# A change to a kernel

A Trainium2 kernel in raw Bass. Each change is traced through the code before it is run; then its result is given, and at the end why.

## The inputs

From the reference program:

~~~python
kernel_name = 'mk_perceiver_d2_seqx_r4_52f1ef'
~~~

The reference program's inputs, by name, type and shape:

~~~text
x: float32 [8, 64, 256]
ctx_1024: float32 [8, 1024, 256]
mask_BxSxS2_bk0: bool [8, 64, 1024]
L0_xattn_Wq: float32 [256, 256]
L0_xattn_Wkv: float32 [512, 256]
L0_xattn_Wo: float32 [256, 256]
L0_xattn_nbias: float32 [1]
L0_attn_W_B: float32 [256, 256]
L0_attn_b_B: float32 [256]
L0_attn_W_C: float32 [256, 256]
L0_attn_b_C: float32 [256]
L0_attn_W_dt1: float32 [256, 64]
L0_attn_b_dt1: float32 [64]
L0_attn_W_dt2: float32 [64, 256]
L0_attn_b_dt2: float32 [256]
L0_attn_omega_base: float32 [256]
L0_attn_D: float32 [256]
L0_attn_W_out: float32 [256, 256]
L0_attn_b_out: float32 [256]
L0_ffn_q_w: float32 [256, 256]
L0_ffn_q_b: float32 [256]
L0_ffn_k_w: float32 [256, 128]
L0_ffn_k_b: float32 [128]
L0_ffn_v_w: float32 [256, 128]
L0_ffn_v_b: float32 [128]
L0_ffn_o_w: float32 [256, 256]
L0_ffn_o_b: float32 [256]
L0_ffn_router_w: float32 [256, 8]
L0_ffn_router_b: float32 [8]
L0_ffn_w1: float32 [8, 256, 512]
L0_ffn_b1: float32 [8, 512]
L0_ffn_w2: float32 [8, 512, 256]
L0_ffn_b2: float32 [8, 256]
L1_xattn_w_q: float32 [256, 1024]
L1_xattn_w_k: float32 [256, 1024]
L1_xattn_w_v: float32 [256, 1024]
L1_xattn_w_o: float32 [1024, 256]
L1_attn_Wq: float32 [256, 512]
L1_attn_bq: float32 [512]
L1_attn_Wk: float32 [256, 512]
L1_attn_bk: float32 [512]
L1_attn_Wv: float32 [256, 512]
L1_attn_bv: float32 [512]
L1_attn_Wo: float32 [512, 256]
L1_attn_bo: float32 [256]
L1_attn_alpha: float32 [8, 64]
L1_attn_aug_param: float32 [1, 8, 64]
L1_attn_ln_scale: float32 [256]
L1_attn_ln_bias: float32 [256]
L1_ffn_Wg: float32 [256, 8]
L1_ffn_bg: float32 [8]
L1_ffn_W1: float32 [8, 256, 1024]
L1_ffn_b1: float32 [8, 1024]
L1_ffn_W2: float32 [8, 1024, 256]
L1_ffn_b2: float32 [8, 256]
~~~

## The kernel

This version passes the check below. Parts that the changes do not touch are left out, as marked.

~~~python
import concourse.bass as bass
from concourse import mybir
from contextlib import ExitStack
F32 = mybir.dt.float32
F32R = mybir.dt.float32r
BF16 = mybir.dt.bfloat16
U8 = mybir.dt.uint8
ALU = mybir.AluOpType
ACT = mybir.ActivationFunctionType
AX = mybir.AxisListType.X
P = 128
B, T, D = 8, 64, 256
NT = B * T
TT = NT // P
DC = D // P
S = 1024
# ... lines 17 to 35 left out
    def step(ins, wait=True):
        count[0] += 1
        ins.then_inc(sem, 1)
        if wait:
            engine.wait_ge(sem, count[0])
    return step
class Core:
# ... lines 43 to 47 left out
        self.ident = self.sb("ident", [P, P])
# ... lines 49 to 68 left out
    def warm(self, bank, count):
        for _ in range(count):
            self.nc.tensor.matmul(self.bank(bank)[:, 0:P], self.ident[:], self.ident[:], start=True, stop=True)
# ... lines 72 to 119 left out
    def tensor(self, eng, warm=12):
# ... lines 121 to 129 left out
def product3(nc, out, a, b, start, stop, skip=False):
    for n, (i, j) in enumerate(((0, 0), (0, 1), (1, 0))):
        last = nc.tensor.matmul(out, a[i], b[j], start=start and n == 0, stop=stop and n == 2,
                                skip_group_check=skip)
    return last
def xattn0(core, x_d, ctxT_d, maskT_d, wqT_d, wkvT_d, woT_d, nbias_d):
    nc = core.nc
    H, HD = 16, 16
    HC = P // HD
    RT, HR = 4, 2
    NU, NP = 4, 4
# ... lines 141 to 143 left out
    with ExitStack() as ctx:
# ... lines 145 to 169 left out
        x_in, wkv_in, w_in, const = sem("x_in"), sem("wkv_in"), sem("w_in"), sem("const")
# ... lines 171 to 180 left out
        o_ready, y_psum, x_out = sem("o_ready"), sem("y_psum"), sem("x_out")
        norm = Norm(core, "a")
        ident, x = core.ident, core.x
# ... lines 184 to 209 left out
        def _(pool):
# ... lines 211 to 216 left out
            step(g.affine_select(out=headmask[:], in_=headmask[:], compare_op=ALU.is_ge, fill=0.0,
                                 base=0, pattern=[[-HD, HC]], channel_multiplier=1))
            step(g.affine_select(out=headmask[:], in_=headmask[:], compare_op=ALU.is_ge, fill=0.0,
                                 base=HD - 1, pattern=[[HD, HC]], channel_multiplier=-1))
# ... lines 221 to 229 left out
        def _(act):
            A = nc.scalar
# ... lines 232 to 308 left out
        def _(dve):
# ... lines 310 to 320 left out
            def clamp(n):
# ... lines 322 to 327 left out
                side = slice(256 * (n % 2), 256 * (n % 2) + 256)
# ... lines 329 to 370 left out
        def _(pe):
            t = nc.tensor
            w2 = (wkv_hi, wkv_lo)
# ... lines 374 to 393 left out
            def scores(n):
# ... lines 395 to 400 left out
                for c in range(DC):
                    first = 256 * (n % 2) + P * c
                    for r in range(RT):
                        rows = slice(32 * r, 32 * r + 32)
# ... lines 405 to 488 left out
def memory0(core, a):
# ... lines 490 to 494 left out
    with ExitStack() as ctx:
# ... lines 496 to 510 left out
        phi, k, sn, cs, half = wide("phi"), wide("k"), wide("sn"), wide("cs"), wide("half")
        content, cr, ci, mr, mi = wide("content"), wide("cr"), wide("ci"), wide("mr"), wide("mi")
        base = sb("base", [P, TT, D])
        w_in, const, pool_step, dve_step = sem("w_in"), sem("const"), sem("pool_step"), sem("dve_step")
# ... lines 515 to 519 left out
        ret_ready, y_psum, base_ready, x_out = sem("ret_ready"), sem("y_psum"), sem("base_ready"), sem("x_out")
# ... lines 521 to 658 left out
class Gate:
# ... lines 660 to 670 left out
        self.inn, self.const = sem("in"), sem("const")
# ... lines 672 to 682 left out
        V = self.c.nc.vector
# ... lines 684 to 703 left out
        last = V.scalar_tensor_tensor(w[:], self.rank[:], float(self.top), p[:], ALU.is_lt, ALU.mult)
# ... lines 705 to 713 left out
    def scalar(self, act):
        A = self.c.nc.scalar
# ... lines 716 to 725 left out
class Experts:
    LAG, RH, RG = 2, 4, 4
    def __init__(self, core, ctx, tag, gate, hidden, func, in_ready, in_count):
        self.c, self.tag, self.gate, self.func = core, tag, gate, func
        self.F, self.NF = hidden, hidden // P
        self.in_ready, self.in_count = in_ready, in_count
        sb = lambda name, shape, dt=F32: core.sb(tag + name, shape, dt, ctx)
        NF, HF = self.NF, self.NF // 2
        self.HF = HF
        self.w1 = [sb(f"_w1_{i}", [P, DC, HF * P]) for i in range(2)]
        self.w2 = [sb(f"_w2_{i}", [P, HF, D]) for i in range(2)]
        self.w1p = [[sb(f"_w1_{i}_{n}", [P, DC, HF * P], F32R) for n in ("hi", "lo")] for i in range(2)]
        self.w2p = [[sb(f"_w2_{i}_{n}", [P, HF, D], F32R) for n in ("hi", "lo")] for i in range(2)]
        self.b1, self.b2 = sb("_b1", [P, E, NF]), sb("_b2", [E, D])
# ... lines 740 to 743 left out
        self.b_in = sem("b_in")
# ... lines 745 to 748 left out
        self.h_psum, self.h_ready, self.h_hi, self.h_lo = sem("h_psum"), sem("h_ready"), sem("h_hi"), sem("h_lo")
# ... lines 750 to 754 left out
    def load(self, sp, e, i, w1_d, w2_d):
        rows = self.HF * P
        one = slice(e, e + 1) if isinstance(e, int) else bass.ds(e, 1)
# ... lines 758 to 794 left out
    def high(self, act, e, i):
        raw, (hi, _) = self.parts()[i]
        NF, HF = self.NF, self.HF
# ... lines 798 to 800 left out
        self.c.nc.scalar.copy(hi[:], raw[:]).then_inc(self.hi[i], 1)
# ... lines 802 to 804 left out
    def scalar(self, act, inT):
        A, NF = self.c.nc.scalar, self.NF
        def body(e):
            for f in range(NF):
# ... lines 809 to 812 left out
                A.activation(self.h[:, f % self.RH, :], self.c.bank(f % 4), self.func,
                             bias=bias).then_inc(self.h_ready, 1)
                act.wait_ge(self.h_ready, n + 1)
                self.wait_slot(act, self.y, e, f, self.RG)
                A.copy(self.hp[0][:, f % self.RG, :], self.h[:, f % self.RH, :]).then_inc(self.h_hi, 1)
# ... lines 818 to 822 left out
        A.copy(self.inp[0][:], inT[:]).then_inc(self.in_hi, 1)
        self.gate.scalar(act)
        act.wait_ge(self.b_in, 32)
        each(act, E, body)
        act.wait_ge(self.gate.wT_psum, 1)
        A.copy(self.gate.wT[:], self.c.bank(0)[0:E, :]).then_inc(self.gate.wT_ready, 1)
    def vector(self, dve, step, inT):
        V, x = self.c.nc.vector, self.c.x
        def low(e, f):
            dve.wait_ge(self.h_hi, self.NF * e + f + 1)
            V.tensor_tensor(self.hp[1][:, f % self.RG, :], self.h[:, f % self.RH, :],
                            self.hp[0][:, f % self.RG, :].bitcast(F32), ALU.subtract).then_inc(self.h_lo, 1)
# ... lines 835 to 847 left out
        V.tensor_tensor(self.inp[1][:], inT[:], self.inp[0][:].bitcast(F32), ALU.subtract).then_inc(self.in_lo, 1)
# ... lines 849 to 858 left out
    def tensor(self, pe):
        t, NF, HF = self.c.nc.tensor, self.NF, self.HF
        def first(e, f):
# ... lines 862 to 864 left out
            self.wait_slot(pe, self.h_ready, e, f, 4)
# ... lines 866 to 893 left out
        pe.wait_ge(self.h_ready, NF * E)
# ... lines 895 to 908 left out
        self.rw, self.rb, self.w1, self.b1, self.w2, self.b2 = weights
# ... lines 910 to 945 left out
def ffn0(core, a):
    nc = core.nc
    H, HD = 16, 8
    HP = H // 2
    with ExitStack() as ctx:
# ... lines 951 to 957 left out
        with ExitStack() as inner:
# ... lines 959 to 970 left out
            w_in, const, pool_step, dve_step = sem("w_in"), sem("const"), sem("pool_step"), sem("dve_step")
# ... lines 972 to 980 left out
            def _(sp):
# ... lines 982 to 987 left out
                sp.dma_start(bv[:], a["L0_ffn_v_b"].partition_broadcast(P)).then_inc(w_in, 16)
# ... lines 989 to 991 left out
            def _(pool):
                step = stepper(pool, pool_step)
                step(nc.gpsimd.memset(headmask[:], 1.0))
                step(nc.gpsimd.affine_select(out=headmask[:], in_=headmask[:], compare_op=ALU.is_ge, fill=0.0,
                                             base=0, pattern=[[-HD, H]], channel_multiplier=1))
                nc.gpsimd.affine_select(out=headmask[:], in_=headmask[:], compare_op=ALU.is_ge, fill=0.0,
                                        base=HD - 1, pattern=[[HD, H]], channel_multiplier=-1
                                        ).then_inc(const, 1)
                nc.gpsimd.memset(vd[:], 0.0).then_inc(const, 1)
                pool.wait_ge(const, 2)
# ... lines 1002 to 1009 left out
            def _(act):
# ... lines 1011 to 1015 left out
                act.wait_ge(const, 2)
                act.wait_ge(v_psum, 1)
                vp = core.ps[2][:].rearrange("p (b h g d) -> p b h g d", b=B, h=HP, g=2)
                for g in range(2):
                    half = slice(T * g, T * g + T)
                    nc.scalar.copy(vd[half, :, :, g, :], vp[half, :, :, g, :]).then_inc(vd_ready, 1)
                for j in range(TT):
# ... lines 1023 to 1028 left out
                    nc.scalar.copy(pT[:, j % 2, :], core.ps[2][:]).then_inc(pT_ready, 1)
                act.wait_ge(oT_psum, 1)
                nc.scalar.copy(aoT[:], core.bank(7)).then_inc(oT_ready, 1)
# ... lines 1032 to 1036 left out
            def _(dve):
# ... lines 1038 to 1041 left out
                dve.wait_ge(const, 2)
# ... lines 1043 to 1046 left out
                for j in range(TT + 1):
                    if j < TT:
# ... lines 1049 to 1053 left out
                        V.tensor_tensor(pr[:, j % 2, :, :], sp, bc(mx[:, j, :], 2, T),
                                        ALU.subtract).then_inc(s_shifted, 1)
# ... lines 1056 to 1128 left out
def xattn1(core, a):
    nc = core.nc
    H, HD = 16, 64
# ... lines 1132 to 1134 left out
    with ExitStack() as ctx:
# ... lines 1136 to 1140 left out
        HALF = HP // 2
# ... lines 1142 to 1148 left out
        def one(v, b):
            return v[b, :, :] if isinstance(b, int) else v[bass.ds(b, 1), :, :].rearrange("o p f -> (o p) f")
        def load_features(sp, b):
            sp.dma_start(rawT[:], one(a["ctxT"], b).rearrange("(c p) k -> p c k", p=P)).then_inc(t_in, 16)
        def load_keys(sp, b):
            sp.dma_start(raw[:], one(a["ctx"], b).rearrange("(k p) d -> p k d", p=P)).then_inc(n_in, 16)
        def queries_of(b, half):
            cols = slice(HALF * P * half, HALF * P * (half + 1))
            return qc[:, :, b, cols] if isinstance(b, int) else \
                qc[:, :, bass.ds(b, 1), cols].rearrange("p c o n -> p c (o n)")
        def act_queries(b, half):
            cols = slice(HALF * P * half, HALF * P * (half + 1))
            nc.scalar.copy(qb[0][:, :, cols], queries_of(b, half)).then_inc(qb_hi, 1)
        def dve_queries(dve, b, half):
            cols = slice(HALF * P * half, HALF * P * (half + 1))
            dve.wait_ge(qb_hi, 2 * b + half + 1)
            nc.vector.tensor_tensor(qb[1][:, :, cols], queries_of(b, half), qb[0][:, :, cols].bitcast(F32),
                                    ALU.subtract).then_inc(qb_lo, 1)
        def pool_features(pool, b):
            for i in range(4):
                c, cols = i // 2, slice(S // 2 * (i % 2), S // 2 * (i % 2 + 1))
                pool.wait_ge(t_hi, 2 * b + c + 1)
                nc.gpsimd.tensor_tensor(cT[1][:, c, cols], rawT[:, c, cols], cT[0][:, c, cols].bitcast(F32),
                                        ALU.subtract).then_inc(t_lo, 1)
# ... lines 1173 to 1199 left out
        with ExitStack() as inner:
# ... lines 1201 to 1209 left out
            NB = 4
# ... lines 1211 to 1218 left out
            def _(pool):
                for i in range(2):
                    pool.wait_ge(wk_hi, i + 1)
                    ps = slice(HALF * i, HALF * (i + 1))
                    nc.gpsimd.tensor_tensor(wk2[1][:, ps, :], wk[:, ps, :], wk2[0][:, ps, :].bitcast(F32),
                                            ALU.subtract).then_inc(wk_lo, 1)
# ... lines 1225 to 1229 left out
            def _(act):
                def high(p):
                    act.wait_ge(q_psum, p + 1)
                    nc.scalar.copy(q2[0][:, p, :], core.bank(2 + p % 2)).then_inc(q_hi, 1)
# ... lines 1234 to 1238 left out
                for p in range(HP):
                    high(p)
                    if p < 2:
                        act.wait_ge(wk_in, 16)
                        ps = slice(HALF * p, HALF * (p + 1))
                        nc.scalar.copy(wk2[0][:, ps, :], wk[:, ps, :]).then_inc(wk_hi, 1)
                    elif p < 4:
                        act.wait_ge(t_in, 16)
                        nc.scalar.copy(cT[0][:, p - 2, :], rawT[:, p - 2, :]).then_inc(t_hi, 1)
                for half in range(2):
# ... lines 1249 to 1252 left out
                    act.wait_ge(c_act, HP * (half + 1))
                    act.wait_ge(c_dve, HP * (half + 1))
                    act_queries(0, half)
            @block.vector
            def _(dve):
                norm.vector(dve, stepper(dve, dve_step))
                for p in range(HP):
                    dve.wait_ge(q_hi, p + 1)
                    nc.vector.tensor_tensor(q2[1][:, p, :], core.bank(2 + p % 2), q2[0][:, p, :].bitcast(F32),
                                            ALU.subtract).then_inc(q_lo, 1)
                for half in range(2):
# ... lines 1264 to 1271 left out
                    dve.wait_ge(c_dve, HP * (half + 1))
                    dve_queries(dve, 0, half)
            @block.tensor
            def _(pe):
                def unit(u):
                    h, c = u // DC, u % DC
                    pe.wait_ge(q_lo, h // 2 + 1)
                    if u >= NB:
                        pe.wait_ge(c_dve if u % 2 else c_act, (u - NB) // 2 + 1)
                    rows = slice(HD * (h % 2), HD * (h % 2) + HD)
                    product3(nc, core.bank(4 + u % NB), [w[rows, h // 2, c * P:(c + 1) * P] for w in wk2],
                             [q[rows, h // 2, :] for q in q2], True, True).then_inc(c_psum, 1)
# ... lines 1284 to 1300 left out
        with ExitStack() as inner:
# ... lines 1302 to 1321 left out
            def _(pool):
                def keys(b):
                    for i in range(4):
                        ks = slice(KT // 4 * i, KT // 4 * (i + 1))
                        pool.wait_ge(n_hi, 2 * b + i // 2 + 1)
                        nc.gpsimd.tensor_tensor(cN[1][:, ks, :], raw[:, ks, :], cN[0][:, ks, :].bitcast(F32),
                                                ALU.subtract).then_inc(n_lo, 1)
# ... lines 1329 to 1333 left out
            def _(act):
                def context_features(b):
                    act.wait_ge(t_in, 16 * b + 16)
                    wait_if_positive(act, s_psum, HP * b)
                    for c in range(DC):
                        nc.scalar.copy(cT[0][:, c, :], rawT[:, c, :]).then_inc(t_hi, 1)
                def context_keys(b):
                    act.wait_ge(n_in, 16 * b + 16)
                    wait_if_positive(act, o_psum, HP * b)
                    for i in range(2):
                        ks = slice(KT // 2 * i, KT // 2 * (i + 1))
                        nc.scalar.copy(cN[0][:, ks, :], raw[:, ks, :]).then_inc(n_hi, 1)
# ... lines 1346 to 1388 left out
            def _(dve):
                def low(b, p):
                    dve.wait_ge(pT_hi, HP * b + p + 1)
                    g = (p // 2) % 2
                    cols = slice(P * (p % 2), P * (p % 2) + P)
                    nc.vector.tensor_tensor(pT[1][:, g, :, cols], core.ps[2][:].rearrange("p (k n) -> p k n", n=P),
                                            pT[0][:, g, :, cols].bitcast(F32), ALU.subtract).then_inc(pT_lo, 1)
# ... lines 1396 to 1448 left out
        with ExitStack() as inner:
# ... lines 1450 to 1452 left out
            v_psum, oT_act, oT_dve, y_psum, x_out = (sem("v_psum"), sem("oT_act"), sem("oT_dve"), sem("y_psum"),
# ... lines 1454 to 1456 left out
            def _(act):
                for p in range(0, HP, 2):
                    act.wait_ge(v_psum, p + 1)
                    nc.scalar.copy(oT[:, p, :], core.bank(p % 4)).then_inc(oT_act, 1)
            @block.vector
            def _(dve):
# ... lines 1463 to 1465 left out
                for j in range(2):
                    dve.wait_ge(y_psum, j + 1)
# ... lines 1468 to 1471 left out
            def _(pe):
# ... lines 1473 to 1486 left out
                for j in range(TT):
# ... lines 1488 to 1491 left out
                    if j % 2:
                        last.then_inc(y_psum, 1)
def attn1(core, a, mixture):
    nc = core.nc
    H, HD = 8, 64
    HC = H * HD // P
# ... lines 1498 to 1500 left out
    with ExitStack() as ctx:
# ... lines 1502 to 1514 left out
        at, mx, sm = sb("at", [P, TT, H]), sb("mx", [P, TT]), sb("sm", [P, TT])
        atT = sb("atT", [H, NT])
        y = sb("y", [P, TT, D])
        w_in, const, pool_step, dve_step = sem("w_in"), sem("const"), sem("pool_step"), sem("dve_step")
# ... lines 1519 to 1527 left out
        y_psum, out_ready, x_out, rest_ready = sem("y_psum"), sem("out_ready"), sem("x_out"), sem("rest_ready")
# ... lines 1529 to 1531 left out
        def _(sp):
# ... lines 1533 to 1540 left out
            for dst, src in ((bo, "bo"), (lns, "ln_scale"), (lnb, "ln_bias")):
                sp.dma_start(dst[:], a["L1_attn_" + src].partition_broadcast(P)).then_inc(end_in, 16)
# ... lines 1543 to 1545 left out
        def _(pool):
# ... lines 1547 to 1549 left out
            g.memset(carry[:].rearrange("p (b t) -> p b t", t=T)[:, :, 0:1], 0.0).then_inc(const, 1)
            step(g.memset(sel[:], 1.0))
            step(g.affine_select(out=sel[:], in_=sel[:], compare_op=ALU.is_ge, fill=0.0, base=0,
                                 pattern=[[2 * HD, HC], [-HD, H]], channel_multiplier=1))
            g.affine_select(out=sel[:], in_=sel[:], compare_op=ALU.is_ge, fill=0.0, base=HD - 1,
                            pattern=[[-2 * HD, HC], [HD, H]], channel_multiplier=-1).then_inc(const, 1)
            step(g.memset(selT[:], 1.0))
            step(g.affine_select(out=selT[:], in_=selT[:], compare_op=ALU.is_ge, fill=0.0, base=0,
                                 pattern=[[2 * HD, HC], [1, P]], channel_multiplier=-HD))
            g.affine_select(out=selT[:], in_=selT[:], compare_op=ALU.is_ge, fill=0.0, base=HD - 1,
                            pattern=[[-2 * HD, HC], [-1, P]], channel_multiplier=HD).then_inc(const, 1)
            pool.wait_ge(decay_ready, 1)
            pool.wait_ge(const, 1)
# ... lines 1563 to 1574 left out
        def _(act):
            A = nc.scalar
            norm.scalar(act)
            act.wait_ge(w_in, WEIGHTS)
            A.activation(decay[:], alpha[:], ACT.Sigmoid).then_inc(decay_ready, 1)
            for c in range(HC):
                act.wait_ge(q_psum, c + 1)
                A.activation(q[:, c, :], core.bank(2 + c % 2), ACT.Identity, bias=bq[:, c:c + 1]).then_inc(q_ready, 1)
            for c in range(HC):
                act.wait_ge(q_ready, c + 1)
                A.activation(sig[:, c, :], q[:, c, :], ACT.Sigmoid, scale=aug[:, c:c + 1]).then_inc(sig_ready, 1)
            for c in range(HC):
                if c == HC // 2:
                    act.wait_ge(shifted, 1)
                    A.activation(at[:], at[:], ACT.Exp, scale=HD ** -0.5).then_inc(exp_ready, 1)
                act.wait_ge(v_psum, c + 1)
                A.activation(v[:, c, :], core.bank(6 + c % 2), ACT.Identity, bias=bv[:, c:c + 1]).then_inc(v_ready, 1)
            act.wait_ge(atT_psum, 1)
            A.copy(atT[:], core.bank(1)[0:H, :]).then_inc(atT_ready, 1)
            norm2.scalar_std(act)
        @block.vector
        def _(dve):
# ... lines 1597 to 1610 left out
            V.tensor_tensor(at[:], lg, bc(mx[:], 2, H), ALU.subtract).then_inc(shifted, 1)
            dve.wait_ge(exp_ready, 1)
            step(V.reduce_sum(sm[:], at[:], AX))
            step(V.reciprocal(sm[:], sm[:]))
            V.tensor_tensor(at[:], at[:], bc(sm[:], 2, H), ALU.mult).then_inc(at_ready, 1)
# ... lines 1616 to 1625 left out
            for j in range(TT):
                dve.wait_ge(y_psum, j + 1)
# ... lines 1628 to 1634 left out
        def _(pe):
# ... lines 1636 to 1652 left out
            pe.wait_ge(const, 3)
# ... lines 1654 to 1661 left out
            for j in range(TT):
                last = t.transpose(core.bank(1)[0:H, j * P:(j + 1) * P], at[:, j, :], core.ident[:])
# ... lines 1664 to 1668 left out
            for c in range(HC):
                pe.wait_ge(o_ready, c + 1)
                for j in range(TT):
                    last = t.matmul(core.bank(Y_BANKS[j])[:, 0:D], prod[:, c, j * P:(j + 1) * P], wo[:, c, :],
                                    start=c == 0, stop=c == HC - 1, skip_group_check=True)
                    if c == HC - 1:
                        last.then_inc(y_psum, 1)
class Routed:
    RING = 8
    EARLY = 6
    BS = 64
    def __init__(self, core, ctx, tag, weights, norm, out_d):
        self.c, self.tag, self.norm, self.out_d = core, tag, norm, out_d
        self.rw_d, self.rb_d, self.w1_d, self.b1_d, self.w2_d, self.b2_d = weights
        self.F = 8 * P
        self.NF = self.F // P
        self.EXTRA = (NT - 1) // self.BS
        self.NB = E + self.EXTRA
        self.NP = (self.NB + 1) // 2
        self.NG = (self.NP + 1) // 2
        sb = lambda name, shape, dt=F32: core.sb(tag + name, shape, dt, ctx)
        self.w1 = [sb(f"_w1_{i}", [P, DC, self.F]) for i in range(self.EARLY)]
        self.w2 = [sb(f"_w2_{i}", [P, self.NF, D]) for i in range(self.EARLY)]
        self.b1 = [sb(f"_b1_{i}", [P, self.F]) for i in range(self.EARLY // 2 - 1)]
        self.rw, self.rb = sb("_gate_w", [P, DC, E]), sb("_gate_b", [P, E])
        self.slots = sb("_slots", [P, 2 * P * self.NG])
        self.rows = sb("_rows", [P, self.NP])
        self.order, self.first = sb("_order", [P, E]), sb("_first", [P, E])
        self.steps, self.index = sb("_steps", [P, self.EXTRA]), sb("_index", [P, self.EXTRA])
        self.tri, self.one = sb("_tri", [P, P], BF16), sb("_one", [P, P], BF16)
        self.eye, self.ones = sb("_eye", [P, P], BF16), sb("_ones", [P, P])
        sem = lambda name: core.sem(tag + "_" + name)
        self.gate_in, self.b_in, self.const = sem("gate_in"), sem("b_in"), sem("const")
        self.pool_step = sem("pool_step")
        self.w1_in = [sem(f"w1_{i}_in") for i in range(self.RING)]
        self.w2_in = [sem(f"w2_{i}_in") for i in range(self.RING)]
        self.b1_in = [sem(f"b1_{i}_in") for i in range(self.RING // 2)]
    def load_w1(self, sp, k, e):
        one = slice(e, e + 1) if isinstance(e, int) else bass.ds(e, 1)
        i = k % self.RING
        sp.dma_start(self.w1[i][:], self.w1_d[one, :, :].rearrange("o (c p) f -> (o p) c f", p=P)
                     ).then_inc(self.w1_in[i], 16)
    def load_w2(self, sp, k, e):
        one = slice(e, e + 1) if isinstance(e, int) else bass.ds(e, 1)
        i = k % self.RING
        sp.dma_start(self.w2[i][:], self.w2_d[one, :, :].rearrange("o (f p) d -> (o p) f d", p=P)
                     ).then_inc(self.w2_in[i], 16)
    def load_b1(self, sp, k, e):
# ... lines 1717 to 1722 stand in the diff
    def blocks(self, p):
        return [k for k in (2 * p, 2 * p + 1) if k < self.NB]
    def prepare_sync(self, sp):
        sp.dma_start(self.rw[:], self.rw_d.rearrange("(c p) e -> p c e", p=P)).then_inc(self.gate_in, 16)
        sp.dma_start(self.rb[:], self.rb_d.partition_broadcast(P)).then_inc(self.gate_in, 16)
        for k in range(self.EARLY):
            self.load_w1(sp, k, k)
            if k < self.EARLY - 2:
                self.load_b1(sp, k, k)
            self.load_w2(sp, k, k)
    CONSTANTS = 10
    def prepare_gpsimd(self, pool):
        g = self.c.nc.gpsimd
# ... lines 1736 to 1742 stand in the diff
        g.iota(self.index[:], [[1, self.EXTRA]], base=0, channel_multiplier=0, **exact).then_inc(self.const, 1)
        g.memset(self.one[:], 1.0).then_inc(self.const, 1)
        g.memset(self.ones[:], 1.0).then_inc(self.const, 1)
        step(g.memset(self.tri[:], 1.0))
        g.affine_select(out=self.tri[:], in_=self.tri[:], compare_op=ALU.is_gt, fill=0.0, base=0,
                        pattern=[[1, P]], channel_multiplier=-1).then_inc(self.const, 1)
# ... lines 1749 to 1761 stand in the diff
            late = range(self.EARLY, RING)
            self.w1 += [sb(f"_w1_{i}", [P, DC, self.F]) for i in late]
            self.w2 += [sb(f"_w2_{i}", [P, NF, D]) for i in late]
            self.b1 += [sb(f"_b1_{i}", [P, self.F]) for i in range(len(self.b1), RP)]
            self.b2 = sb("_b2", [E, D])
            xs = [sb("_x_" + n, [P, TT, D], F32R) for n in ("hi", "lo")]
            lg, ex = sb("_lg", [P, TT, E]), sb("_ex", [P, TT, E])
            mx, sm, top = sb("_mx", [P, TT]), sb("_sm", [P, TT]), sb("_top", [P, TT])
            cand, best = sb("_cand", [P, TT, E]), sb("_best", [P, TT])
            mine = sb("_mine", [P, TT, E], BF16)
            mineT = sb("_mineT", [E, NT])
# ... lines 1773 to 1779 left out
            permT = [sb(f"_permT{i}", [P, NT], F32R) for i in range(2)]
# ... lines 1781 to 1783 left out
            hT = [sb(f"_hT{i}", [P, 4, P]) for i in range(2)]
# ... lines 1785 to 1788 left out
            counts, mineT_psum, mineT_ready = sem("counts"), sem("mineT_psum"), sem("mineT_ready")
# ... lines 1790 to 1793 left out
            h_ready, hT_psum, hT_ready, y_psum = sem("h_ready"), sem("hT_psum"), sem("hT_ready"), sem("y_psum")
            y_hi, y_lo, placed = sem("y_hi"), sem("y_lo"), sem("placed")
            x_out, stored = sem("x_out"), sem("stored")
            gather_bank, y_bank, route_bank = core.bank(0), core.bank(1), core.bank(7)
            h_bank = lambda n: core.bank(2 + n % 2)
            hT_bank = lambda n: core.bank(4 if n % 2 == 0 else 7)
            acc = lambda j: core.bank(5 + j // 2)[:, D * (j % 2):D * (j % 2) + D]
            block = ctx.enter_context(nc.Block())
            @block.sync
            def _(sp):
                def reload(p, experts):
                    sp.wait_ge(h_psum, 2 * (p - RP + 1))
                    for k, e in zip(self.blocks(p), experts):
                        self.load_w1(sp, k, e)
                    sp.wait_ge(h_biased, 2 * (p - RP + 1))
                    for k, e in zip(self.blocks(p), experts):
                        self.load_b1(sp, k, e)
                    sp.wait_ge(y_psum, 2 * (p - RP + 1))
                    for k, e in zip(self.blocks(p), experts):
                        self.load_w2(sp, k, e)
                sp.dma_start(self.b2[:], self.b2_d).then_inc(self.b_in, 16)
                for k in range(self.EARLY - 2, RING):
# ... lines 1816 to 1822 left out
                for p in range(E // 2, NP):
                    reload(p, chosen[2 * p - E:2 * p - E + 2])
                rows = self.out_d.rearrange("(j p) d -> p j d", p=P)
                for i in range(2):
                    sp.wait_ge(x_out, 2 * i + 2)
                    sp.dma_start(rows[:, 2 * i:2 * i + 2, :], x[:, 2 * i:2 * i + 2, :]).then_inc(stored, 16)
                sp.wait_ge(stored, 32)
            @block.scalar
            def _(act):
                A = nc.scalar
                norm.scalar(act)
                act.wait_ge(norm.xn, TT)
                A.copy(xs[0][:], xn[:]).then_inc(xs_hi, 1)
                act.wait_ge(shifted, 1)
                A.activation(ex[:], lg[:], ACT.Exp).then_inc(exped, 1)
                act.wait_ge(mineT_psum, 1)
                A.copy(mineT[:], y_bank[0:E, :]).then_inc(mineT_ready, 1)
                act.wait_ge(row_psum, 1)
                A.copy(slotrow[:], route_bank).then_inc(row_ready, 1)
                def turned(n):
# ... lines 1843 to 1866 stand in the diff
                step = stepper(dve, dve_step)
                norm.vector(dve, step)
                dve.wait_ge(xs_hi, 1)
                V.tensor_tensor(xs[1][:], xn[:], xs[0][:].bitcast(F32), ALU.subtract).then_inc(xs_lo, 1)
                dve.wait_ge(self.const, self.CONSTANTS)
                dve.wait_ge(self.gate_in, 32)
                dve.wait_ge(logits, 1)
                by_expert = lambda cols: route_bank[:, cols].rearrange("p (j e) -> p j e", e=E)
                step(V.tensor_tensor(lg[:], by_expert(slice(0, TT * E)), bc(self.rb[:], 1, TT), ALU.add))
                step(V.reduce_max(mx[:], lg[:], AX))
                V.tensor_tensor(lg[:], lg[:], bc(mx[:], 2, E), ALU.subtract).then_inc(shifted, 1)
# ... lines 1878 to 1883 left out
                rank, total = by_expert(slice(32, 64)), route_bank[:, 64:64 + E]
# ... lines 1885 to 1887 left out
                step(V.tensor_tensor(first_x[:], last_x[:], extra[:], ALU.subtract))
                step(V.scalar_tensor_tensor(jump[:], first_x[:], float(BS), self.first[:], ALU.mult, ALU.add))
                step(V.scalar_tensor_tensor(over[:], rank, float(BS), bc(jump[:], 1, TT), ALU.is_ge, ALU.mult))
# ... lines 1891 to 1894 left out
                step(V.tensor_scalar(best[:], best[:], float(BS), float(E * BS), ALU.mult, ALU.add))
                step(V.tensor_tensor(slot[:], best[:], place[:], ALU.add))
                def gather_map(g):
                    if g >= 2:
                        dve.wait_ge(g_psum, g - 1)
                    for j in range(TT):
                        V.tensor_scalar(perm[g % 2][:, j, :], self.slots[:, 2 * P * g:2 * P * g + 2 * P],
                                        slot[:, j:j + 1], None, ALU.is_equal).then_inc(perm_ready, 1)
                def gathered(g):
                    dve.wait_ge(g_psum, g + 1)
                    if g >= 2:
                        dve.wait_ge(h_psum, 4 * (g - 1))
                    V.tensor_copy(xg[g % 2][:], gather_bank.rearrange("p (c n) -> p c n", c=DC)).then_inc(xg_ready, 1)
                def scatter_map(k):
                    if k >= 2:
                        dve.wait_ge(placed, k - 1)
                    V.tensor_scalar(permT[k % 2][:], slotrow[:], self.rows[:, k:k + 1], None,
                                    ALU.is_equal).then_inc(permT_ready, 1)
                gather_map(0)
# ... lines 1914 to 1921 stand in the diff
                dve.wait_ge(exped, 1)
                step(V.reduce_sum(sm[:], ex[:], AX), False)
# ... lines 1924 to 1948 stand in the diff
                        biased(n)
                    if n % 4 == 1 and n // 4 + 1 < NG:
                        gathered(n // 4 + 1)
                    if n % 4 == 2 and n // 4 + 2 < NG:
                        gather_map(n // 4 + 2)
                    if n % 2 == 1 and 1 <= n // 2 < NP:
                        scatter_map(n // 2)
                dve.wait_ge(placed, NP)
                for j in range(TT):
                    V.scalar_tensor_tensor(x[:, j, :], acc(j), top[:, j:j + 1], x[:, j, :], ALU.mult,
                                           ALU.add).then_inc(x_out, 1)
            @block.tensor
            def _(pe):
# ... lines 1962 to 1969 left out
                pe.wait_ge(self.const, self.CONSTANTS)
                pe.wait_ge(mine_ready, 1)
                for j in range(TT):
                    for i in range(j + 1):
                        t.matmul(route_bank[:, 32 + j * E:32 + (j + 1) * E], self.tri[:] if i == j else self.one[:],
                                 mine[:, i, :], start=i == 0, stop=i == j)
                for i in range(TT):
                    last = t.matmul(route_bank[:, 64:64 + E], self.one[:], mine[:, i, :], start=i == 0,
                                    stop=i == TT - 1)
                last.then_inc(counts, 1)
# ... lines 1980 to 1986 stand in the diff
                        pe.wait_ge(xg_ready, g)
                    for c in range(DC):
                        for j in range(TT):
                            for i in range(2):
                                last = t.matmul(gather_bank[:, 2 * P * c:2 * P * c + 2 * P],
                                                xs[i][:, j, c * P:(c + 1) * P], perm[g % 2][:, j, :],
                                                start=j == 0 and i == 0, stop=j == TT - 1 and i == 1)
                    last.then_inc(g_psum, 1)
                def hidden(n):
                    p, i = n // 2, n % 2
                    if i == 0:
                        pe.wait_ge(xg_ready, p // 2 + 1)
                        for k in self.blocks(p):
                            pe.wait_ge(self.w1_in[k % RING], 16 * (k // RING) + 16)
# ... lines 2001 to 2010 stand in the diff
                    pe.wait_ge(h_ready, n + 1)
                    if n == 1:
# ... lines 2013 to 2022 stand in the diff
                    pe.wait_ge(hT_ready, n + 1)
                    if i == 0:
                        for k in self.blocks(p):
                            pe.wait_ge(self.w2_in[k % RING], 16 * (k // RING) + 16)
# ... lines 2027 to 2046 stand in the diff
                pe.wait_ge(diag_ready, TT)
# ... lines 2048 to 2059 stand in the diff
                        turn(n - 1)
                    if 2 <= n <= NCH + 1:
# ... lines 2062 to 2067 stand in the diff
    with ExitStack() as ctx:
        norm = Norm(core, "j")
        mixture = Routed(core, ctx, "k", [a["L1_ffn_" + n] for n in ("Wg", "bg", "W1", "b1", "W2", "b2")], norm, out)
        attn1(core, a, mixture)
        mixture.run()
def program(nc, a, out):
    with ExitStack() as ctx:
        core = Core(nc, ctx)
        xattn0(core, a["x"], a["ctxT"], a["maskT"], a["L0_xattn_Wq"], a["L0_xattn_Wkv"], a["L0_xattn_Wo"],
# ... lines 2077 to 2112 left out
~~~

## The check

Each version is built for the chip and then run in the instruction-level simulator with its race detector on. The run must end, and the outputs must be finite and agree with the reference within bounds. A version can fail by a data race, a semaphore race, a deadlock, NaN or inf, wrong values, a read of memory that it has not written, or a refusal by the build. The simulator fills memory that was never written with NaN and refuses most reads of bytes that still belong to an earlier tile.

## Change 1, to the kernel above

~~~diff
--- before.py
+++ after.py
@@ -1717,6 +1717,13 @@
         one = slice(e, e + 1) if isinstance(e, int) else bass.ds(e, 1)
         p, first = k // 2, self.BS * (k % 2)
         i = p % (self.RING // 2)
+        if k == self.NB - 1:
+            for half in range(2):
+                cols = slice(self.F // 2 * half, self.F // 2 * (half + 1))
+                sp.dma_start(self.b1[i][self.BS * half:self.BS * (half + 1), 0:self.F // 2],
+                             self.b1_d[one, cols].rearrange("o f -> (o f)").partition_broadcast(self.BS)
+                             ).then_inc(self.b1_in[i], 16)
+            return
         sp.dma_start(self.b1[i][first:first + self.BS, :],
                      self.b1_d[one, :].rearrange("o f -> (o f)").partition_broadcast(self.BS)
                      ).then_inc(self.b1_in[i], 16)
@@ -1736,7 +1743,7 @@
         step = stepper(pool, self.pool_step)
         exact = dict(allow_small_or_imprecise_dtypes=True)
         g.iota(self.slots[:], [[1, 2 * P * self.NG]], base=0, channel_multiplier=0, **exact).then_inc(self.const, 1)
-        g.iota(self.rows[:], [[P, self.NP]], base=0, channel_multiplier=1, **exact).then_inc(self.const, 1)
+        step(g.iota(self.rows[:], [[P, self.NP]], base=0, channel_multiplier=1, **exact))
         g.iota(self.order[:], [[1, E]], base=-E, channel_multiplier=0, **exact).then_inc(self.const, 1)
         g.iota(self.first[:], [[-self.BS, E]], base=(E - 1) * self.BS, channel_multiplier=0, **exact).then_inc(self.const, 1)
         g.iota(self.steps[:], [[self.BS, self.EXTRA]], base=self.BS, channel_multiplier=0, **exact).then_inc(self.const, 1)
@@ -1749,13 +1756,17 @@
         step(g.memset(self.eye[:], 0.0))
         g.affine_select(out=self.eye[:], in_=self.eye[:], compare_op=ALU.not_equal, fill=1.0, base=0,
                         pattern=[[-1, P]], channel_multiplier=1).then_inc(self.const, 1)
+        last = self.NP - 1
+        pool.wait_ge(self.const, self.CONSTANTS - 1)
+        g.iota(self.rows[self.BS:P, last:last + 1], [[0, 1]], base=P * last, channel_multiplier=1,
+               **exact).then_inc(self.const, 1)
     def run(self):
         core, nc, norm, tag = self.c, self.c.nc, self.norm, self.tag
         x, xn, xnT = core.x, core.xn, core.xnT
         NP, NG, NF, RING, EXTRA, BS = self.NP, self.NG, self.NF, self.RING, self.EXTRA, self.BS
-        NCH = 2 * NP
+        NCH = 2 * NP - 1
         RP = RING // 2
-        rows_of = lambda p: BS * len(self.blocks(p))
+        alone = lambda p: p == NP - 1
         with ExitStack() as ctx:
             sb = lambda name, shape, dt=F32: core.sb(tag + name, shape, dt, ctx)
             sem = lambda name: core.sem(tag + "_" + name)
@@ -1843,24 +1854,20 @@
                     act.wait_ge(hT_psum, n + 1)
                     if n >= 2:
                         act.wait_ge(y_psum, n - 1)
-                    rows = rows_of(n // 2)
-                    A.copy(hT[n % 2][:, :, 0:rows],
-                           hT_bank(n)[:, 0:4 * rows].rearrange("p (f n) -> p f n", f=4)).then_inc(hT_ready, 1)
+                    A.copy(hT[n % 2][:], hT_bank(n).rearrange("p (f n) -> p f n", f=4)).then_inc(hT_ready, 1)
                 def high(p):
-                    act.wait_ge(y_psum, 2 * p + 2)
+                    act.wait_ge(y_psum, min(2 * p + 2, NCH))
                     if p >= 2:
                         act.wait_ge(placed, p - 1)
-                    rows = rows_of(p)
-                    A.copy(y[p % 2][0][0:rows, :], y_bank[0:rows, 0:D]).then_inc(y_hi, 1)
-                for n in range(NCH + 3):
+                    A.copy(y[p % 2][0][:], y_bank[:, 0:D]).then_inc(y_hi, 1)
+                for n in range(NCH + 4):
                     if n >= 4 and n % 2 == 0:
                         high((n - 4) // 2)
                     if 1 <= n <= NCH:
                         turned(n - 1)
                     if n < NCH:
                         act.wait_ge(h_biased, n + 1)
-                        rows = rows_of(n // 2)
-                        A.activation(h[n % 2][0:rows, :], h[n % 2][0:rows, :], ACT.Silu).then_inc(h_ready, 1)
+                        A.activation(h[n % 2][:], h[n % 2][:], ACT.Silu).then_inc(h_ready, 1)
             @block.vector
             def _(dve):
                 V = nc.vector
@@ -1914,8 +1921,6 @@
                 for j in range(TT):
                     V.tensor_scalar(diag[:, j, :], core.ident[:], slot[:, j:j + 1], None,
                                     ALU.mult).then_inc(diag_ready, 1)
-                gathered(0)
-                gather_map(1)
                 step(V.tensor_tensor(before[:], bc(last_x[:], 1, EXTRA), bc(self.index[:], 2, E), ALU.is_le))
                 step(V.reduce_sum(owner[:], before[:], AX))
                 V.tensor_scalar(expert[:], owner[:], float(E - 1), None, ALU.min).then_inc(expert_ready, 1)
@@ -1924,25 +1929,24 @@
                 step(V.reduce_max(top[:], ex[:], AX))
                 step(V.reciprocal(sm[:], sm[:]))
                 step(V.tensor_tensor(top[:], top[:], sm[:], ALU.mult))
+                gathered(0)
+                gather_map(1)
                 dve.wait_ge(row_ready, 1)
                 scatter_map(0)
                 def biased(n):
                     p, i = n // 2, n % 2
                     dve.wait_ge(h_psum, n + 1)
                     if i == 0:
-                        dve.wait_ge(self.b1_in[p % RP], 32 * (p // RP) + 16 * len(self.blocks(p)))
+                        dve.wait_ge(self.b1_in[p % RP], 32 * (p // RP) + 32)
                     if n >= 2:
                         dve.wait_ge(hT_psum, n - 1)
-                    rows = rows_of(p)
-                    V.tensor_tensor(h[n % 2][0:rows, :], h_bank(n)[0:rows, :],
-                                    self.b1[p % RP][0:rows, 4 * P * i:4 * P * i + 4 * P], ALU.add
+                    V.tensor_tensor(h[n % 2][:], h_bank(n), self.b1[p % RP][:, 4 * P * i:4 * P * i + 4 * P], ALU.add
                                     ).then_inc(h_biased, 1)
                 def low(p):
                     dve.wait_ge(y_hi, p + 1)
-                    rows = rows_of(p)
-                    V.tensor_tensor(y[p % 2][1][0:rows, :], y_bank[0:rows, 0:D],
-                                    y[p % 2][0][0:rows, :].bitcast(F32), ALU.subtract).then_inc(y_lo, 1)
-                for n in range(NCH + 3):
+                    V.tensor_tensor(y[p % 2][1][:], y_bank[:, 0:D], y[p % 2][0][:].bitcast(F32), ALU.subtract
+                                    ).then_inc(y_lo, 1)
+                for n in range(NCH + 4):
                     if n >= 4 and n % 2 == 0:
                         low((n - 4) // 2)
                     if n < NCH:
@@ -1980,7 +1984,7 @@
                 for j in range(TT):
                     last = t.matmul(y_bank[0:E, j * P:(j + 1) * P], mine[:, j, :], self.eye[:], start=True, stop=True)
                 last.then_inc(mineT_psum, 1)
-                core.warm(6, 16)
+                core.warm(2, 9)
                 def gather(g):
                     pe.wait_ge(perm_ready, TT * (g + 1))
                     if g >= 1:
@@ -2001,10 +2005,11 @@
                     if n >= 2:
                         pe.wait_ge(h_biased, n - 1)
                     for c in range(DC):
-                        for k in self.blocks(p):
-                            first, at = P * (p % 2) + BS * (k % 2), BS * (k % 2)
+                        for side in range(2):
+                            k, part = (2 * p, side) if alone(p) else (2 * p + side, i)
+                            first, at = P * (p % 2) + BS * (k % 2), BS * side
                             last = t.matmul(h_bank(n)[at:at + BS, :], xg[(p // 2) % 2][:, c, first:first + BS],
-                                            self.w1[k % RING][:, c, 4 * P * i:4 * P * i + 4 * P], start=c == 0,
+                                            self.w1[k % RING][:, c, 4 * P * part:4 * P * part + 4 * P], start=c == 0,
                                             stop=c == DC - 1)
                     last.then_inc(h_psum, 1)
                 def turn(n):
@@ -2013,10 +2018,8 @@
                         pe.wait_ge(row_ready, 1)
                     if n >= 2:
                         pe.wait_ge(hT_ready, n - 1)
-                    rows = rows_of(n // 2)
                     for f in range(4):
-                        last = t.transpose(hT_bank(n)[:, rows * f:rows * f + rows], h[n % 2][0:rows, f * P:(f + 1) * P],
-                                           core.ident[0:rows, 0:rows])
+                        last = t.transpose(hT_bank(n)[:, P * f:P * f + P], h[n % 2][:, f * P:(f + 1) * P], core.ident[:])
                     last.then_inc(hT_psum, 1)
                 def output(n):
                     p, i = n // 2, n % 2
@@ -2027,20 +2030,21 @@
                         if p >= 1:
                             pe.wait_ge(y_lo, p)
                     for f in range(4):
-                        for k in self.blocks(p):
-                            at = BS * (k % 2)
+                        for side in range(2):
+                            k, part = (2 * p, side) if alone(p) else (2 * p + side, i)
+                            at = BS * side
                             last = t.matmul(y_bank[at:at + BS, 0:D], hT[n % 2][:, f, at:at + BS],
-                                            self.w2[k % RING][:, 4 * i + f, :], start=i == 0 and f == 0,
-                                            stop=i == 1 and f == 3)
+                                            self.w2[k % RING][:, 4 * part + f, :], start=i == 0 and f == 0,
+                                            stop=(i == 1 or alone(p)) and f == 3)
                     last.then_inc(y_psum, 1)
                 def scatter(k):
                     pe.wait_ge(permT_ready, k + 1)
                     pe.wait_ge(y_lo, k + 1)
-                    rows = rows_of(k)
                     for j in range(TT):
                         for i in range(2):
-                            last = t.matmul(acc(j), permT[k % 2][0:rows, j * P:(j + 1) * P], y[k % 2][i][0:rows, :],
-                                            start=False, stop=k == NP - 1 and i == 1, skip_group_check=True)
+                            last = t.matmul(acc(j), permT[k % 2][:, j * P:(j + 1) * P], y[k % 2][i][:],
+                                            start=k == 0 and i == 0 and j % 2 == 0, stop=k == NP - 1 and i == 1,
+                                            skip_group_check=True)
                     last.then_inc(placed, 1)
                 pe.wait_ge(xs_lo, 1)
                 gather(0)
@@ -2048,12 +2052,7 @@
                 for j in range(TT):
                     last = t.matmul(route_bank[:, j * P:(j + 1) * P], self.ones[:], diag[:, j, :], start=True, stop=True)
                 last.then_inc(row_psum, 1)
-                pe.wait_ge(mineT_ready, 1)
-                pe.wait_ge(self.b_in, 16)
-                for j in range(TT):
-                    t.matmul(acc(j), mineT[:, j * P:(j + 1) * P], self.b2[:], start=j % 2 == 0, stop=False,
-                             skip_group_check=True)
-                for n in range(NCH + 3):
+                for n in range(NCH + 4):
                     if n < NCH:
                         hidden(n)
                     if 1 <= n <= NCH:
@@ -2062,6 +2061,12 @@
                         output(n - 2)
                     if n % 4 == 1 and n // 4 + 1 < NG:
                         gather(n // 4 + 1)
+                    if n == NCH + 2:
+                        pe.wait_ge(mineT_ready, 1)
+                        pe.wait_ge(self.b_in, 16)
+                        for j in range(TT):
+                            t.matmul(acc(j), mineT[:, j * P:(j + 1) * P], self.b2[:], start=False, stop=False,
+                                     skip_group_check=True)
                     if n >= 4 and n % 2 == 0:
                         scatter((n - 4) // 2)
 def attn1_ffn1(core, a, out):
~~~

### Trace

1. Hunks in order.
- `load_b1`: the last block loads its bias as two half-DMAs into `b1[i][0:64]` and `[64:128]`, columns 0:512, each +16 on `b1_in[i]`.
- `rows` iota: moves from `const` to `pool_step`.
- New iota on `rows[BS:P, last]`, after a wait for `const` ≥ 9, +1 on `const`.
- `NCH = 2*NP-1`; `alone` replaces `rows_of`.
- ScalarE: full-row copies, `y_psum` wait capped at NCH, loop to `NCH+4`.
- VectorE: `gathered(0)` and `gather_map(1)` move later; the `b1_in` wait is always +32; full rows; loop to `NCH+4`.
- `warm(6,16)` becomes `warm(2,9)`.
- `hidden`, `turn`, `output`: two sides always; the last pair splits the hidden dimension over the sides.
- `scatter`: full rows, gains a `start` flag.
- The `b2` matmuls move to `n == NCH+2` with `start=False`; the PE loop runs to `NCH+4`.

2. Constants. The line defining E is left out. `slice(32, 64)` holds TT·E columns with TT=4, so E=8. EXTRA=511//64=7, NB=15, NP=8, NG=4, RP=4, NCH=15. `blocks(7)=[14]`. Loops run n=0..18, which is 19 trips, equal to the old 16+3.

3. Does `const` still total 10? Old increments: slots, rows, order, first, steps, index, one, ones, tri, eye = 10. Removing rows leaves 9, and the new iota makes 10. `pool.wait_ge(self.const, self.CONSTANTS - 1)` needs all nine, and the tenth is issued only after that wait, so 9 has one meaning. The `step` on the first `rows` iota waits for completion before the overwrite. `self.const` is named `tag + "_const"`, separate from attn1's `const`. VectorE and PE wait for 10, which covers the new iota. GpSimd writes SBUF from partition 64, a quadrant start.

4. What values does the new iota write? The arguments are `base=P * last` = 896, `channel_multiplier=1`, on partitions 64..127. The intended map is known from `output`: y rows 0:64 hold block 14's partial sum over f 0..3, and rows 64:128 the partial over f 4..7 for the same tokens. Both need `rows` = 896..959. If the channel counts from the operand's first partition, the iota gives 896+0..63 and both halves scatter to the same tokens and add. If it counts the absolute partition, it gives 960..1023. Those are block 15's slots, which no token has, so half the sum would be dropped for block 14. The Trainium skill does not say which holds for iota. Its page "DVE: scalar operands, raw-bit mode, write accounting and state across instructions" states that VectorE's flops go by channel counted from the instruction's start partition. That concerns another engine and only suggests the relative reading. Under the absolute reading, an error appears only if block 14, the seventh overflow block, holds tokens. Seven overflow blocks need the sum of (ceil(count/64) − 1) over the experts that hold tokens to reach 7. With tokens on all 8 experts, that occurs only for very particular counts of the 512 tokens. This access stays open, with low exposure.

5. Bias loads. For k=14: p=7, i=3. `b1_in[3]` receives 32 from pair 3 and 32 from the two halves, 64 in total. `biased(14)` waits 32·1+32=64, the full count. `reload(7)` issues after `h_biased` ≥ 2·(7−4+1)=8, that is after `biased(7)`, the last reader of pair 3's bias. That reader had passed the wait for 32, so the value 32 cannot be met by later DMAs. `biased(14)` has i=0 and reads `b1[3][:, 0:512]`. Rows 0:64 hold columns 0:512 of the bias and rows 64:128 hold 512:1024, matching `part=side`. The destinations are disjoint.

6. `hidden(14)`: p=7, k=14. `first`=128, `at`=0 or 64, `w1[6]` columns 0:512 or 512:1024. The waits are `w1_in[6]` ≥ 32, `xg_ready` ≥ 4 and `h_biased` ≥ 13. The Trainium skill page "PSUM — Partial Sum Buffer" states that a start clears bits only in the bank's quadrants written, so side 1's start leaves side 0's group intact. All 128 rows of bank 2 are written, so the full-row reads in `biased`, Silu and `turn` find data.

7. `turn(14)` and `output(14)`. `hT[0][:, f, 0:64]` holds features f·128 of the first half and `[:, f, 64:128]` those of the second. The w2 index `4*part+f` matches. Start is at f=0 with i=0, and stop is at f=3 through `alone`. `y_psum` totals 15. `high(7)` at n=18 waits min(16,15)=15, which is reachable. For p≤6 the wait is 2p+2 ≤ 14, unchanged. `reload` waits at most 8. For n≤13, `2*p+side` equals the old `blocks(p)`.

8. Tail for deadlock. PE: `hidden(14)` at n=14, `turn(14)` at 15, `output(14)` at 16 (waits `y_lo` ≥ 7 and `hT_ready` ≥ 15), `scatter(6)` at 16, `b2` at 17, `scatter(7)` at 18. `high(6)` at ScalarE n=16 needs `y_psum` ≥ 14, from PE n=15, and `placed` ≥ 5, from n=12. `low(6)` follows at VectorE n=16. `turned(14)` at ScalarE n=15 needs `hT_psum` 15 and `y_psum` 13. `scatter_map(7)` at n=15 needs `placed` ≥ 6, from `scatter(5)` at PE n=14, which needs `low(5)` at n=14, earlier on VectorE. `placed` reaches 8. No cycle appears.

9. Accumulator flags. `acc(0)` and `acc(1)` share bank 5; `acc(2)` and `acc(3)` share bank 6. In `scatter(0)`, j=0, i=0 starts and clears bank 5's bits on all four quadrants. i=1 adds. j=1, i=0 finds clear bits and overwrites, then adds. Bank 6 behaves the same from j=2. No later start touches banks 5 or 6. The `b2` matmuls add at n=17 onto set bits, ahead of `scatter(7)`, and matmuls complete in program order on TensorE, so `placed` ≥ 8 covers them.

10. Waits removed with the moved block: `mineT_ready` and `b_in`. Did `mineT_ready` guard anything besides `mineT`? ScalarE copies `mineT` from `y_bank`, and `output(0)` overwrites `y_bank`. `output(0)` waits `hT_ready` ≥ 1, incremented by `turned(0)`, a later ScalarE instruction. `turned(0)` also follows `row_ready` and a Silu. The Trainium skill page on PSUM calls ScalarE's queue strict FIFO, and the increments fire on completion, so the earlier copy is finished by then. The first write to banks 5 and 6 now comes later than before, and after the same PE waits but for `mineT_ready` and `b_in`.

11. `warm(2, 9)` writes bank 2, columns 0:128. Who last used bank 2? attn1 (its q activations, among others, read it), in an earlier block. The printed lines of `run` use banks 0, 1 and 7 before this point. The norm's banks are in left-out lines. PE has passed `mine_ready`, which lies downstream of the norm's outputs through the logits. `hidden(0)` then restarts bank 2 on the same engine before VectorE reads it after `h_psum`.

12. Moved `gathered(0)` and `gather_map(1)`. They need only `g_psum` ≥ 1, and `gather(0)` needs `gather_map(0)` and `xs_lo`. The code now before them waits on `exped`, which depends on `shifted`, issued earlier. `diag_ready` also precedes them. Only timing shifts.

13. Weighing. Semaphore totals agree, the tail has no cycle, and the accumulator flags follow the written-bit rule. The riskiest new access is the partial-partition iota. It is ordered by the `step` and the wait for `const` ≥ 9, and its values are right under start-relative channels and probably unexercised otherwise. Next is the `y_bank` reuse, closed by `pe.wait_ge(hT_ready, n + 1)`. The forecast is a pass.

Verdict before the run: it passes the check (chance of passing: 80 in 100).

### Result

The version passed the check. It also gave the right result on a Trainium2 chip.

## Why change 1 passed

A near version failed with a data race:

~~~text
RaceCondition: Serialization hazard (Pool instruction with Q7 core 0 writing SBUF partitions 64-79 then Pool instruction with Q7 core 4 writing SBUF partitions 64-79): the earlier instruction is Pool instruction #156 and engine Pool is only synchronized with Pool instructions through #155 when the current instruction issues; two Q7 cores both reading, or both writing, the same 16 SBUF partitions at the same time can corrupt data and hang the Pool engine (seen on trn2 hardware). Make the Pool engine wait for the earlier instruction's completion before it issues the current one.
Earlier instruction:
[cut]
~~~

From that version to this one:

~~~diff
--- before.py
+++ after.py
@@ -1738,5 +1738,5 @@
                 self.load_b1(sp, k, k)
             self.load_w2(sp, k, k)
-    CONSTANTS = 11
+    CONSTANTS = 10
     def prepare_gpsimd(self, pool):
         g = self.c.nc.gpsimd
@@ -1745,7 +1745,4 @@
         g.iota(self.slots[:], [[1, 2 * P * self.NG]], base=0, channel_multiplier=0, **exact).then_inc(self.const, 1)
         step(g.iota(self.rows[:], [[P, self.NP]], base=0, channel_multiplier=1, **exact))
-        last = self.NP - 1
-        g.iota(self.rows[self.BS:P, last:last + 1], [[0, 1]], base=P * last, channel_multiplier=1,
-               **exact).then_inc(self.const, 2)
         g.iota(self.order[:], [[1, E]], base=-E, channel_multiplier=0, **exact).then_inc(self.const, 1)
         g.iota(self.first[:], [[-self.BS, E]], base=(E - 1) * self.BS, channel_multiplier=0, **exact).then_inc(self.const, 1)
@@ -1760,4 +1757,8 @@
         g.affine_select(out=self.eye[:], in_=self.eye[:], compare_op=ALU.not_equal, fill=1.0, base=0,
                         pattern=[[-1, P]], channel_multiplier=1).then_inc(self.const, 1)
+        last = self.NP - 1
+        pool.wait_ge(self.const, self.CONSTANTS - 1)
+        g.iota(self.rows[self.BS:P, last:last + 1], [[0, 1]], base=P * last, channel_multiplier=1,
+               **exact).then_inc(self.const, 1)
     def run(self):
         core, nc, norm, tag = self.c, self.c.nc, self.norm, self.tag
~~~

The riskiest new access is the iota on `self.rows[self.BS:P, last:last + 1]`. In a Pool compute instruction the Q7 cores count from the operand's start partition, so this iota, starting at partition 64, has core 0 writing partitions 64-79. A 128-partition instruction gives those partitions to core 4. The message states the rule: two cores writing the same 16 partitions at once can corrupt data and hang the Pool engine, whichever tensors they write.

In the near version the partial iota carried no wait behind it and was followed by the `self.order[:]` iota. The names are cut, but this pair matches the message: core 0 on partitions 64-79 first, then core 4, and the two versions differ only in this iota's place, its wait and its count. The Trainium skill's "GPSIMD Engine Reference" warns that consecutive Pool instructions are no barrier between cores. The other unwaited iotas and memsets printed in the passing kernel all start at partition 0, so each core keeps its own partitions.

The passing version moves the iota to the end of `prepare_gpsimd`, so the `self.order[:]` iota no longer follows it. `pool.wait_ge(self.const, self.CONSTANTS - 1)` needs all nine earlier increments, and the `step` instructions wait on their own completion, so no earlier writer is in flight. `CONSTANTS` returns to 10: nine plus one. The call of `prepare_gpsimd` is left out, so what Pool issues after this iota cannot be read; the simulator pass shows no hazard there, and the chip run gave the right result.

The trace in hindsight. Step 3 found the deciding wait but read it only as a count and an overwrite order; it missed the Q7 core hazard, and closed on "a quadrant start". It never examined the Pool instruction after the iota, which is left out.

Step 8 is right in "`placed` ≥ 5, from n=12": `scatter(4)` gives the fifth increment at trip 12, so that figure holds; its other counts hold too. Step 11 slips in listing bank 0 among the banks used before `core.warm(2, 9)`: the printed lines use only banks 1 and 7 there, and `gather(0)` writes bank 0 afterwards.

Step 4 guessed at iota's channel numbering; the pass cannot separate the readings unless block 14 holds tokens (not run). Steps 2 and 11 rested on left-out lines; the pass settles step 11's bank 2 doubt for the simulator.

To carry over. When a change adds a Pool instruction whose operand starts at a partition other than 0, check that a completion wait or an explicit drain separates it from the Pool instructions before and after it that write (or, for an input, read) the same partitions from another start partition, even in other tensors, because a different Q7 core then serves those partitions.
